# A change to a kernel

A Trainium2 kernel in raw Bass. Each change is traced through the code before it is run; then its result is given, and at the end why.

## The inputs

From the reference program:

~~~python
kernel_name = 'mk_decoder_preln_d1_seqx_r4_d495e4'
~~~

The reference program's inputs, by name, type and shape:

~~~text
x: float32 [2, 1024, 256]
ctx_1024: float32 [2, 154, 256]
fside_Bx16xSxS2_0: float32 [2, 16, 1024, 154]
mask_Bx16xSxS2_bk1: bool [2, 16, 1024, 154]
L0_attn_w_qkv: float32 [256, 768]
L0_attn_w_out: float32 [512, 256]
L0_attn_alpha: float32 [16]
L0_attn_beta: float32 [16]
L0_xattn_Wq: float32 [256, 1024]
L0_xattn_bq: float32 [1024]
L0_xattn_Wk: float32 [256, 1024]
L0_xattn_bk: float32 [1024]
L0_xattn_Wv: float32 [256, 1024]
L0_xattn_bv: float32 [1024]
L0_xattn_Wo: float32 [1024, 256]
L0_xattn_bo: float32 [256]
L0_ffn_gate_w: float32 [8, 256]
L0_ffn_gate_b: float32 [8]
L0_ffn_w1: float32 [8, 256, 352]
L0_ffn_b1: float32 [8, 352]
L0_ffn_w3: float32 [8, 256, 352]
L0_ffn_b3: float32 [8, 352]
L0_ffn_w2: float32 [8, 352, 256]
L0_ffn_b2: float32 [8, 256]
L0_ffn_sw1: float32 [256, 352]
L0_ffn_sb1: float32 [352]
L0_ffn_sw3: float32 [256, 352]
L0_ffn_sb3: float32 [352]
L0_ffn_sw2: float32 [352, 256]
L0_ffn_sb2: float32 [256]
~~~

## The kernel

This version passes the check below. Parts that the changes do not touch are left out, as marked.

~~~python
from contextlib import ExitStack
import numpy as np
import concourse.bass as bass
from concourse import mybir
ALU = mybir.AluOpType
ACT = mybir.ActivationFunctionType
AX = mybir.AxisListType
F32 = mybir.dt.float32
U8 = mybir.dt.uint8
I32 = mybir.dt.int32
U32 = mybir.dt.uint32
P = 128
B = 2
S = 1024
D = 256
N = B * S
NT = N // P
NCH = 4
CT = 512
H = 16
SK = 154
HK = 160
PW = 2 * SK
NE = 8
F = 352
MT = [(0, 128), (128, 128), (256, 96)]
BIG = 3.0e38
RG = 17 * P
NS = (2 * N + NE * (P - 1)) // P
XW = D + 1
XROWS = NE * RG + 7 * P
ZROWS = 2 * N + NE * P + 7 * P
class Engine:
    def __init__(self, sem):
        self.sem, self.count, self.items = sem, 0, []
    def do(self, fn, *waits, sig=True):
        self.items.append((waits, fn, sig))
        self.count += sig
        return (self.sem, self.count)
    def dma(self, sem, total, out, in_, *waits):
        self.items.append((waits, lambda e: e.dma_start(out, in_).then_inc(sem, 16), False))
        return (sem, total)
    def wait(self, *waits):
        self.items.append((waits, None, False))
    def play(self, eng):
        seen = {}
        for waits, fn, sig in self.items:
            for sem, value in waits:
                if seen.get(id(sem), 0) < value:
                    eng.wait_ge(sem, value)
                    seen[id(sem)] = value
            if fn is not None:
                ins = fn(eng)
                if sig:
                    ins.then_inc(self.sem, 1)
def decoder(nc, A, xs, zs, out):
    with ExitStack() as ctx:
        def sb(name, shape, dt=F32):
            return ctx.enter_context(nc.sbuf_tensor(name, shape, dt))
        sems = [0]
        def sem():
            sems[0] += 1
            return ctx.enter_context(nc.semaphore(f"s{sems[0]}"))
        pe, dve, act, pool, sp = (Engine(sem()) for _ in range(5))
        banks = [ctx.enter_context(nc.psum_tensor(f"bank{i}", [P, 512], F32)) for i in range(8)]
        freed = [()] * 8
        turn = [0]
        def bank():
            i = turn[0] % 8
            turn[0] += 1
            return i, banks[i], freed[i]
        x = sb("x", [P, NT, D])
        ident = sb("ident", [P, P])
        ones = sb("ones", [P, P])
        cst = sb("cst", [P, 2])
        xn = sb("xn", [P, 4, XW])
        xnT = sb("xnT", [P, 3, 2, CT])
        st = sb("st", [P, 4, 6])
        mv = sb("mv", [P, 4, 2])
        sd = sb("sd", [P, 4])
        rs = sb("rs", [P, 4])
        dec = sb("dec", [P, 2, 2])
        dec2 = sb("dec2", [P, 2, 2])
        carry = sb("carry", [P, 2, 8])
        wq = sb("wq", [P, 2, 1024])
        wo = sb("wo", [P, 8, D])
        bqk = sb("bqk", [P, 2, 8])
        bq8 = sb("bq8", [P, 8])
        boB = sb("boB", [P, D])
        mx = sb("mx", [P, 4, 4, H])
        gw = sb("gw", [P, 2, NE])
        gbB = sb("gbB", [P, NE])
        iot = sb("iot", [P, NE])
        eoff = sb("eoff", [P, NE])
        slot = sb("slot", [P, NS])
        tokid = sb("tokid", [P, NT, 2], I32)
        b13 = sb("b13", [P, 2, 3])
        sw1 = sb("sw1", [P, 2, F])
        sw3 = sb("sw3", [P, 2, F])
        sw2 = sb("sw2", [P, 3, D])
        hA = sb("hA", [P, 256])
        hZ = sb("hZ", [P, 3, 256])
        lg = sb("lg", [P, 4, NE])
        ga = sb("ga", [P, 4, NE])
        gm = sb("gm", [P, 4])
        o1 = sb("o1", [P, NT, NE])
        o2 = sb("o2", [P, NT, NE])
        gt = sb("gt", [P, 4, NE])
        cnt = sb("cnt", [P, 5, NE])
        posf = sb("posf", [P, 2, 4])
        pos = sb("pos", [P, NCH, 2, 4], I32)
        wsel = sb("wsel", [P, 2, NT])
        nti = sb("nti", [P, NE], I32)
        ntf = sb("ntf", [P, NE])
        end = sb("end", [P, NE])
        se = sb("se", [P, 3, NS])
        sei = sb("sei", [P, 2, NS], I32)
        prow = sb("prow", [P, NE], I32)
        KV = sb("KV", [P, 2 * 8 * PW + 2 * 3 * 8 * P])
        kbd = KV[:, 0:4928].rearrange("p (b j n) -> p b j n", b=B, j=8)
        vbd = KV[:, 4928:11072].rearrange("p (b t j n) -> p b t j n", b=B, t=3, j=8)
        eb = KV[:, 0:NE * 960]
        R3 = sb("R3", [P, 6656])
        wqkv = R3[:, 0:1536].rearrange("p (k n) -> p k n", k=2)
        wout = R3[:, 1536:2560].rearrange("p (k n) -> p k n", k=4)
        wk = R3[:, 2560:4608].rearrange("p (k n) -> p k n", k=2)
        wv = R3[:, 4608:6656].rearrange("p (k n) -> p k n", k=2)
        fs = R3[:, 0:2 * 2464].rearrange("p (s h k) -> p s h k", s=2, h=H)
        mk = R3[:, 4928:4928 + 2 * 616].bitcast(U8).rearrange("p (s h k) -> p s h k", s=2, h=H)
        sb2B = R3[:, 6160:6416]
        tri = R3[:, 6416:6544]
        ew2 = R3[:, 0:NE * 768]
        R2 = sb("R2", [P, 5120])
        ctxT = R2[:, 0:616].rearrange("p (k n) -> p k n", k=2)
        ctxV = R2[:, 616:2152].rearrange("p (k b t n) -> p k b t n", k=2, b=B, t=3)
        bvB = R2[:, 2152:3176]
        sel = R2[:, 3176:3304].rearrange("p (j n) -> p j n", j=4)
        selT = R2[0:32, 3304:3816].rearrange("p (j n) -> p j n", j=4)
        pT = R2[:, 0:3072].rearrange("p (s j t q) -> p s j t q", s=2, j=2, t=3)
        oT = R2[:, 3072:5120].rearrange("p (j q) -> p j q", j=8)
        xsl = R2[:, 0:4 * XW].rearrange("p (s n) -> p s n", s=4)
        xsT = R2[:, 1028:1540].rearrange("p (s k q) -> p s k q", s=2, k=2)
        sA = R2[:, 1540:2244].rearrange("p (s n) -> p s n", s=2)
        sZ = R2[:, 2244:2948].rearrange("p (s n) -> p s n", s=2)
        sT = R2[:, 2948:3716].rearrange("p (s m q) -> p s m q", s=2, m=3)
        cmp_ = R2[:, 4740:4740 + NS * NE].rearrange("p (s n) -> p s n", s=NS)
        sY = R2[:, 3716:4740].rearrange("p (s n) -> p s n", s=4)
        R1 = sb("R1", [P, 12800])
        qb = R1[:, 0:1024].rearrange("p (k n) -> p k n", k=2)
        kb = R1[:, 1024:2048].rearrange("p (k n) -> p k n", k=2)
        kvb = R1[:, 2048:3072].rearrange("p (k n) -> p k n", k=2)
        runs = [R1[:, a:a + 4096].rearrange("p (w j n) -> p w j n", w=2, j=4) for a in (3072, 8704)]
        tmp = R1[:, 7168:8192]
        den = R1[0:32, 8192:8704]
        qT = R1[:, 0:2048].rearrange("p (j n) -> p j n", j=8)
        att = R1[:, 2048:12288].rearrange("p (s h k) -> p s h k", s=4, h=H)
        ew13 = R1[:, 0:NE * 1408]
        zb = R1[:, 0:8192].rearrange("p (c w t n) -> p c w t n", c=NCH, w=2, t=4)
        def load(q, parts, *waits):
            s = sem()
            total = 16 * len(parts)
            for o, i in parts:
                q.dma(s, total, o, i, *waits)
            return (s, total)
        def rows(v, n):
            return v.rearrange("(a n) -> a n", a=1).broadcast_to([P, n])
        xv = A["x"].rearrange("b (t p) d -> p (b t) d", p=P)
        outv = out.rearrange("b (t p) d -> p (b t) d", p=P)
        t_x = [load(sp, [(x[:, 0:4, :], xv[:, 0:4, :])])]
        t_cst = load(act, [(ident[:, :], A["ident"]), (dec[:, :, :], A["decay"]), (cst[:, :], A["cst"]),
                           (sel, A["sel"]), (selT, A["selT"])])
        t_wqkv = load(sp, [(wqkv, A["L0_attn_w_qkv"].rearrange("(k p) n -> p k n", p=P))])
        for c in range(1, NCH):
            t_x.append(load(sp, [(x[:, 4 * c:4 * c + 4, :], xv[:, 4 * c:4 * c + 4, :])]))
        t_ctx = load(act, [(ctxT, A["ctxT"].rearrange("(k p) n -> p k n", p=P)),
                           (R2[:, 616:2152].rearrange("p (k n) -> p k n", k=2),
                            A["ctxV"].rearrange("(k p) n -> p k n", p=P)),
                           (bqk[:, :, :], A["bqk"]), (bvB, rows(A["L0_xattn_bv"], 1024))])
        t_wk = load(sp, [(wk, A["L0_xattn_Wk"].rearrange("(k p) n -> p k n", p=P))])
        t_wv = load(sp, [(wv, A["L0_xattn_Wv"].rearrange("(k p) n -> p k n", p=P))])
        t_wout = load(sp, [(wout, A["L0_attn_w_out"].rearrange("(k p) n -> p k n", p=P))])
        t_wq = load(sp, [(wq[:, :, :], A["L0_xattn_Wq"].rearrange("(k p) n -> p k n", p=P))])
        t_wo = load(sp, [(wo[:, :, :], A["L0_xattn_Wo"].rearrange("(k p) n -> p k n", p=P)),
                         (boB[:, :], rows(A["L0_xattn_bo"], D))])
        t_sm = load(sp, [(gw[:, :, :], A["gateT"]), (gbB[:, :], rows(A["L0_ffn_gate_b"], NE)),
                         (b13[:, :, :], A["b13"]),
                         (iot[:, :], A["iota"]), (eoff[:, :], A["eoff"]),
                         (slot[:, :], A["slot"]), (tokid[:, :, :], A["tokid"]),
                         (sw1[:, :, :], A["L0_ffn_sw1"].rearrange("(k p) n -> p k n", p=P)),
                         (sw3[:, :, :], A["L0_ffn_sw3"].rearrange("(k p) n -> p k n", p=P)),
                         (sw2[:, 0:2, :], A["L0_ffn_sw2"][0:256].rearrange("(k p) n -> p k n", p=P)),
                         (sw2[0:96, 2, :], A["L0_ffn_sw2"][256:352])])
        xs_sem = sem()
        xs_total = [0]
        xp_sem = sem()
        sp.dma(xp_sem, 16, xs[NE * RG:XROWS, :], A["pad"][NE * P:15 * P, :])
        t_kz = pool.do(lambda e: e.memset(kbd, 0.0))
        t_vz = pool.do(lambda e: e.memset(vbd, 0.0))
        t_on = pool.do(lambda e: e.memset(ones[:, :], 1.0))
        t_c0 = pool.do(lambda e: e.memset(cnt[:, 4, :], 0.0))
        xn_free = [()]
        ring = [0]
        xnT_free = [(), (), ()]
        def norm(c, ready):
            for i in range(4):
                t = 4 * c + i
                a = dve.do(lambda e, t=t, i=i: e.bn_stats(st[:, i, :], x[:, t, :]), *ready)
                a = dve.do(lambda e, i=i: e.bn_aggr(mv[:, i, :], st[:, i, :]), a)
            s = act.do(lambda e: e.activation(sd[:, :], mv[:, :, 1], ACT.Sqrt, bias=cst[:, 0:1]), a, t_cst)
            r = dve.do(lambda e: e.reciprocal(rs[:, :], sd[:, :]), s)
            for i in range(4):
                t = 4 * c + i
                a = dve.do(lambda e, t=t, i=i: e.tensor_scalar(xn[:, i, 0:D], x[:, t, :], mv[:, i, 0:1],
                                                                rs[:, i:i + 1], ALU.subtract, ALU.mult),
                           r, *xn_free[0])
            xn_free[0] = ()
            return a
        def turned(a):
            r = ring[0] % 3
            ring[0] += 1
            done = []
            for k in range(2):
                n, ps, fr = bank()
                for i in range(4):
                    w = pe.do(lambda e, ps=ps, i=i, k=k: e.transpose(
                        ps[:, i * P:(i + 1) * P], xn[:, i, k * P:(k + 1) * P], ident[:, :]),
                        a, t_cst, *fr, sig=(i == 3))
                g = act.do(lambda e, ps=ps, k=k, r=r: e.copy(xnT[:, r, k, :], ps[:, :]), w, *xnT_free[r])
                freed[n] = (g,)
                done.append(g)
            xn_free[0] += (w,)
            return r, tuple(done)
        t_d = act.do(lambda e: e.activation(dec2[:, :, :], dec[:, :, :], ACT.Exp, scale=-1.0), t_cst)
        t_d = dve.do(lambda e: e.tensor_scalar(dec2[:, :, :], dec2[:, :, :], 1.0, None, ALU.add), t_d)
# ... lines 235 to 242 left out
        def scan(c, rT):
            r, xT = rT
            run = runs[c % 2]
            def project(blk):
                n, ps, fr = bank()
                for k in range(2):
                    w = pe.do(lambda e, ps=ps, k=k, blk=blk: e.matmul(
                        ps[:, :], wqkv[:, k, blk * P:(blk + 1) * P], xnT[:, r, k, :],
                        start=(k == 0), stop=(k == 1)), *xT, t_wqkv, *fr, sig=(k == 1))
                return n, ps, w
            tk = {}
            for name, first, buf in (("k", 2, kb), ("q", 0, qb)):
                for blk in range(2):
                    n, ps, w = project(first + blk)
                    act.do(lambda e, ps=ps: e.activation(tmp[:, 0:512], ps[:, :], ACT.Exp), w, *tmp_free[0])
                    e2 = act.do(lambda e, ps=ps: e.activation(tmp[:, 512:1024], ps[:, :], ACT.Relu))
# ... lines 259 to 294 left out
        def mixed(c):
# ... lines 296 to 298 left out
            for j in range(4):
                w = pe.do(lambda e, ps=ps, j=j: e.matmul(ps[0:32, :], sel[:, j, :], run[:, 0, j, :],
                                                         start=(j == 0), stop=(j == 3)),
                          qk[0, j], t_cst, *fr, sig=(j == 3))
            d = dve.do(lambda e, ps=ps: e.tensor_scalar(den, ps[0:32, :], 1e-6, None, ALU.max), w, *den_free[0])
            freed[n] = (d,)
            d = dve.do(lambda e: e.reciprocal(den, den), d)
            on = []
            for j in range(4):
# ... lines 308 to 312 left out
                freed[n] = (g,)
                on.append(g)
            den_free[0] = (w,)
            for t in range(4):
                n, ps, fr = bank()
                for j in range(4):
                    w = pe.do(lambda e, ps=ps, j=j, t=t: e.matmul(
                        ps[:, 0:D], run[:, 1, j, t * P:(t + 1) * P], wout[:, j, :],
                        start=(j == 0), stop=(j == 3)), on[j], t_wout, *fr, sig=(j == 3))
                g = dve.do(lambda e, ps=ps, c=c, t=t: e.tensor_tensor(
                    x[:, 4 * c + t, :], ps[:, 0:D], x[:, 4 * c + t, :], ALU.add), w)
# ... lines 324 to 327 left out
        def context():
            t_b = dve.do(lambda e: e.tensor_scalar(bq8[:, :], bqk[:, 0, :], 0.125, None, ALU.mult), t_ctx)
            for j in range(8):
                n, ps, fr = bank()
                for k in range(2):
                    w = pe.do(lambda e, ps=ps, k=k, j=j: e.matmul(
                        ps[:, 0:2 * SK], wk[:, k, j * P:(j + 1) * P], ctxT[:, k, :], start=(k == 0), stop=(k == 1)),
                        t_ctx, t_wk, *fr, sig=(k == 1))
                for b in range(B):
                    for r in range(2):
# ... lines 338 to 342 left out
            for b in range(B):
                for t, segs in enumerate([[(0, 128, 0)], [(0, 32, 0), (32, 64, 1), (64, 128, 1)], [(0, 58, 1)]]):
                    for h in range(2):
                        n, ps, fr = bank()
                        for k in range(2):
                            w = pe.do(lambda e, ps=ps, k=k, b=b, t=t, h=h: e.matmul(
                                ps[:, :], ctxV[:, k, b, t, :], wv[:, k, h * 512:(h + 1) * 512],
                                start=(k == 0), stop=(k == 1)), t_ctx, t_wv, *fr, sig=(k == 1))
                        for lo, hi, r in segs:
                            t_v = dve.do(lambda e, ps=ps, b=b, t=t, h=h, lo=lo, hi=hi, r=r: e.tensor_tensor(
# ... lines 353 to 357 left out
            kv_done.extend([t_b, t_k, t_v, w])
        fs_sem = [sem() for _ in range(2)]
        fs_free = [(), ()]
        att_free = [()] * 4
# ... lines 362 to 364 left out
        def queries(u, rT):
# ... lines 366 to 370 left out
            for j in range(8):
                n, ps, fr = bank()
                for k in range(2):
                    w = pe.do(lambda e, ps=ps, k=k, j=j: e.matmul(
                        ps[:, 0:256], wq[:, k, j * P:(j + 1) * P], xnT[:, r, k, cols], start=(k == 0), stop=(k == 1)),
                        *xT, t_wq, *fr, sig=(k == 1))
                g = act.do(lambda e, ps=ps, j=j: e.activation(qT[:, j, :], ps[:, 0:256], ACT.Identity,
                                                              bias=bq8[:, j:j + 1], scale=0.125),
                           w, kv_done[0], *q_free[0])
                freed[n] = (g,)
            xnT_free[r] = (w,)
            return (g,)
        def fetch(t):
            s = t % 2
            sp.dma(fs_sem[s], 0, fs[:, s, :, :], A["fside"][t], *fs_free[s])
            sp.dma(fs_sem[s], 0, mk[:, s, :, :], A["mask"][t])
        def scores(u, tq):
            for t in (2 * u, 2 * u + 1):
# ... lines 389 to 418 left out
        def scaled(u):
            for t in (2 * u, 2 * u + 1):
                a4 = t % 4
                e1 = probs[t]
                g = dve.do(lambda e, a4=a4: e.reciprocal(mx[:, a4, 3, :], mx[:, a4, 2, :]), e1)
                probs[t] = pool.do(lambda e, a4=a4: e.tensor_tensor(
                    att[:, a4, :, 0:SK], att[:, a4, :, 0:SK],
                    mx[:, a4, 3, :].rearrange("p (h a) -> p h a", a=1).broadcast_to([P, H, SK]), ALU.mult), g, e1)
        pT_free = [(), ()]
        oT_free = [()]
        def values(u):
# ... lines 430 to 432 left out
            def product(jj, s, ev):
                n, ps, fr = bank()
                for i in range(2):
                    for tt, m in enumerate([128, 128, 58]):
                        w2 = pe.do(lambda e, ps=ps, i=i, tt=tt, m=m, jj=jj, s=s: e.matmul(
                            ps[:, i * 256:(i + 1) * 256], vbd[0:m, b, tt, 2 * jj + i, :], pT[0:m, s, i, tt, :],
                            start=(tt == 0), stop=(tt == 2)), *ev, kv_done[2], *fr, sig=(tt == 2))
                pT_free[s] = (w2,)
                g = dve.do(lambda e, ps=ps, jj=jj: e.tensor_copy(
                    oT[:, 2 * jj:2 * jj + 2, :], ps[:, :].rearrange("p (i q) -> p i q", i=2)), w2, *oT_free[0])
                freed[n] = (g,)
                oc.append(g)
            for jj in range(4):
                s = jj % 2
                ev = []
                n2, ps2, fr2 = bank()
                for i in range(2):
                    j = 2 * jj + i
                    n, ps, fr = bank()
                    for tt, (lo, m) in enumerate([(0, 128), (128, 128), (256, 58)]):
                        for q in range(2):
# ... lines 454 to 456 left out
                            w = pe.do(lambda e, o=o, a4=a4, j=j, lo=lo, m=m: e.transpose(
                                o, att[:, a4, 2 * j:2 * j + 2, :].rearrange("p r k -> p (r k)")[:, lo:lo + m],
                                ident[:, :]), probs[2 * u + q], *fr, *fr2, sig=(q == 1))
                        if tt == 1:
                            g = act.do(lambda e, ps=ps, s=s, i=i: e.copy(
                                pT[:, s, i, 0:2, :], ps[:, :].rearrange("p (t q) -> p t q", t=2)), w, *pT_free[s])
                            freed[n] = (g,)
                            ev.append(g)
                g = dve.do(lambda e, ps2=ps2, s=s: e.tensor_copy(
                    pT[0:58, s, :, 2, :], ps2[0:58, :].rearrange("p (i q) -> p i q", i=2)), w, *pT_free[s])
                freed[n2] = (g,)
                ev.append(g)
                if pend:
                    product(*pend)
# ... lines 471 to 474 left out
            for q in range(2):
                t = 2 * u + q
                n, ps, fr = bank()
                for j in range(8):
                    w = pe.do(lambda e, ps=ps, j=j, q=q: e.matmul(
                        ps[:, 0:D], oT[:, j, q * P:(q + 1) * P], wo[:, j, :], start=(j == 0), stop=(j == 7)),
                        oc[j // 2], t_wo, *fr, sig=(j == 7))
                g = dve.do(lambda e, ps=ps, t=t: e.tensor_tensor(x[:, t, :], ps[:, 0:D], x[:, t, :], ALU.add),
                           w, *normed[u])
# ... lines 484 to 486 left out
        def per_token(v):
            return v.rearrange("p (t a) -> p t a", a=1).broadcast_to([P, 4, NE])
        def per_expert(v):
            return v.rearrange("p (a n) -> p a n", a=1).broadcast_to([P, 4, NE])
        def dstep(fn, *waits):
            return dve.do(fn, (dve.sem, dve.count), *waits)
        x3 = {}
        added = {}
        gate_done = {}
        def third(c):
# ... lines 497 to 503 left out
            for i in range(4):
                for k in range(2):
                    w = pe.do(lambda e, ps=ps, k=k, i=i: e.matmul(
                        ps[:, NE * i:NE * i + NE], xnT[:, r, k, i * P:(i + 1) * P], gw[:, k, :],
                        start=(k == 0), stop=(k == 1)), *xT, t_sm, *fr, sig=(k == 1))
            p1, p2 = o1[:, 4 * c:4 * c + 4, :], o2[:, 4 * c:4 * c + 4, :]
            lg4 = ps[:, 0:4 * NE].rearrange("p (t n) -> p t n", t=4)
# ... lines 511 to 534 left out
        def placed(c):
# ... lines 536 to 538 left out
            pe.do(lambda e, ps=ps: e.matmul(ps[:, 0:32], tri, gt2, start=True, stop=True),
                  g, t_s2, *fr, sig=False)
            w = pe.do(lambda e, ps=ps: e.matmul(ps[:, 32:64], ones[:, :], gt2, start=True, stop=True), t_on)
            dstep(lambda e: e.tensor_copy(cnt[:, 0, :], cnt[:, 4, :]), t_c0)
# ... lines 543 to 553 left out
            for k in range(2):
# ... lines 555 to 558 left out
                for i in range(4):
                    pool.items.append(((g, ids), lambda e, i=i, k=k: e.indirect_dma_start(
                        out=xs, out_offset=bass.IndirectOffsetOnAxis(
                            ap=pos[:, c, k, i:i + 1].bitcast(U32), axis=0),
                        in_=xn[:, i, :], in_offset=None).then_inc(xs_sem, 16), False))
            xn_scattered[0] = ((xs_sem, xs_total[0]),)
            xn_free[0] += xn_scattered[0]
# ... lines 566 to 568 left out
        def shared_in(c, half):
# ... lines 570 to 572 left out
            for m, (lo, mw) in enumerate(MT):
                n, ps, fr = bank()
                for q, wm in enumerate((sw1, sw3)):
                    for k in range(2):
                        w = pe.do(lambda e, ps=ps, k=k, wm=wm, lo=lo, mw=mw, q=q: e.matmul(
                            ps[0:mw, q * 256:q * 256 + 256], wm[:, k, lo:lo + mw], xnT[:, r, k, cols],
                            start=(k == 0), stop=(k == 1)), *xT, t_sm, *fr, sig=(q == 1 and k == 1))
                a = act.do(lambda e, ps=ps, m=m, mw=mw: e.activation(
                    hA[0:mw, :], ps[0:mw, 0:256], ACT.Identity, bias=b13[0:mw, 0, m:m + 1]), w, *hA_free[0])
# ... lines 582 to 585 left out
                hA_free[0] = (g,)
                zt.append(act.do(lambda e, m=m, mw=mw: e.activation(
                    hZ[0:mw, m, :], hZ[0:mw, m, :], ACT.Silu), g))
            xnT_free[r] = (w,)
            part[c, half] = zt
        def shared_out(c, half):
            zt = part[c, half]
            for i in range(2):
                t = 4 * c + 2 * half + i
                n, ps, fr = bank()
                for m, (lo, mw) in enumerate(MT):
                    w = pe.do(lambda e, ps=ps, m=m, mw=mw, i=i: e.matmul(
                        ps[:, 0:D], hZ[0:mw, m, i * P:(i + 1) * P], sw2[0:mw, m, :],
                        start=(m == 0), stop=(m == 2)), zt[m], *fr, sig=(m == 2))
                g = dve.do(lambda e, ps=ps, t=t: e.tensor_tensor(x[:, t, :], ps[:, 0:D], x[:, t, :], ALU.add),
                           w, *added[c])
# ... lines 602 to 625 left out
        mixed(3)
        late = early + run_free[1] + den_free[0] + (kv_done[3], kv_done[2])
        t_az = pool.do(lambda e: e.memset(att[:, :, :, SK:HK], 0.0), *late)
        for i in range(4):
            att_free[i] = late + (t_az,)
        fs_free[:] = [late, late]
        pT_free[:] = [late, late]
        oT_free[0] = late
        t_s2 = load(sp, [(sb2B, rows(A["L0_ffn_sb2"], D)), (tri, A["tri"])], *late)
        fetch(0)
        fetch(1)
# ... lines 637 to 654 left out
            if u < 7:
                tq = queries(u + 1, rT)
            if u in fill:
                shared_out(*fill[u])
            if u in (2, 4, 6):
                third(u // 2 - 1)
        values(7)
        third(3)
        shared_in(2, 1)
        shared_out(2, 1)
        placed(3)
        late = att_free[3] + oT_free[0] + pT_free[0] + pT_free[1]
        ew_sem, ew2_sem = sem(), sem()
        for ex in range(NE):
            d = ew2_sem
            sp.dma(d, 0, ew2[:, ex * 768:ex * 768 + 512].rearrange("p (k n) -> p k n", k=2),
                   A["L0_ffn_w2"][ex, 0:256].rearrange("(k p) n -> p k n", p=P), *t_r3)
            sp.dma(d, 0, ew2[0:96, ex * 768 + 512:ex * 768 + 768], A["L0_ffn_w2"][ex, 256:352])
        t_ew2 = (ew2_sem, 256)
        sp.dma(ew_sem, 0, eb, A["ebias"].broadcast_to([P, NE * 960]), *late)
        for ex in range(NE):
            for q, wm in enumerate(("L0_ffn_w1", "L0_ffn_w3")):
                sp.dma(ew_sem, 0, ew13[:, ex * 1408 + q * 704:ex * 1408 + q * 704 + 704].rearrange(
                    "p (k n) -> p k n", k=2), A[wm][ex].rearrange("(k p) n -> p k n", p=P))
        t_ew = (ew_sem, 272)
        n_e = cnt[:, 4, :]
        dstep(lambda e: e.tensor_tensor(ntf[:, :], n_e, eoff[:, :], ALU.add))
        t_pr = dstep(lambda e: e.tensor_copy(prow[:, :], ntf[:, :]))
        dstep(lambda e: e.tensor_scalar(ntf[:, :], n_e, 127.0, None, ALU.add))
        dstep(lambda e: e.tensor_copy(nti[:, :], ntf[:, :]))
        dstep(lambda e: e.tensor_single_scalar(nti[:, :], nti[:, :], 7, ALU.logical_shift_right))
        dstep(lambda e: e.tensor_copy(ntf[:, :], nti[:, :]))
        dstep(lambda e: e.tensor_tensor_scan(end[:, :], ones[:, 0:NE], ntf[:, :], 0.0, ALU.mult, ALU.add))
        def by_slot(v):
            return v.rearrange("p (s a) -> p s a", a=1).broadcast_to([P, NS, NE])
        def by_end(v):
            return v.rearrange("p (a n) -> p a n", a=1).broadcast_to([P, NS, NE])
        dstep(lambda e: e.tensor_tensor(cmp_[:, :, :], by_slot(slot[:, :]), by_end(end[:, :]), ALU.is_ge))
        dstep(lambda e: e.tensor_reduce(se[:, 0, :], cmp_[:, :, :], AX.X, ALU.add))
        dstep(lambda e: e.tensor_tensor(cmp_[:, :, :], cmp_[:, :, :], by_end(end[:, :]), ALU.mult))
        dstep(lambda e: e.tensor_reduce(se[:, 1, :], cmp_[:, :, :], AX.X, ALU.max))
        dstep(lambda e: e.tensor_tensor(se[:, 1, :], slot[:, :], se[:, 1, :], ALU.subtract))
        dstep(lambda e: e.tensor_scalar(se[:, 1, :], se[:, 1, :], float(P), None, ALU.mult))
        dstep(lambda e: e.scalar_tensor_tensor(out=se[:, 1, :], in0=se[:, 0, :], scalar=float(RG), in1=se[:, 1, :],
                                               op0=ALU.mult, op1=ALU.add))
        dstep(lambda e: e.tensor_scalar(se[:, 0, :], se[:, 0, :], float(NE - 1), None, ALU.min))
        t_sl = dstep(lambda e: e.tensor_copy(sei[:, :, :], se[:, 0:2, :]))
        shared_in(3, 0)
        shared_out(3, 0)
        shared_in(3, 1)
        shared_out(3, 1)
        def pad(ex):
            def go(e):
                v = e.value_load(prow[0:1, ex:ex + 1], min_val=ex * RG, max_val=ex * RG + N)
                return e.dma_start(xs[bass.ds(v, P), :], A["pad"][ex * P:(ex + 1) * P, :]).then_inc(xp_sem, 16)
            return go
        for ex in range(NE):
            sp.items.append(((t_pr,), pad(ex), False))
        t_xs = (xs_sem, xs_total[0])
        t_xp = (xp_sem, 16 + 16 * NE)
        xl_sem = [sem() for _ in range(4)]
        z_sem = sem()
        z_total = [0]
        xsl_free = [late] * 4
        xsT_free = [late] * 2
        sA_free = [late] * 2
        sT_free = [late] * 2
        sY_free = [late] * 4
        w_reg, b_reg = {}, {}
        def read(s):
            def go(e):
                v = e.value_load(sei[0:1, 1, s:s + 1], min_val=0, max_val=XROWS - P)
                return e.dma_start(xsl[:, s % 4, :], xs[bass.ds(v, P), :]).then_inc(xl_sem[s % 4], 16)
            sp.items.append(((t_sl, t_xs, t_xp, *xsl_free[s % 4]), go, False))
            return (xl_sem[s % 4], 16 * (s // 4 + 1))
        hid = {}
        def first(s):
            tx = read(s)
            i2 = s % 2
            n, ps, fr = bank()
            for k in range(2):
                w = pe.do(lambda e, ps=ps, k=k: e.transpose(ps[:, k * P:(k + 1) * P],
                                                            xsl[:, s % 4, k * P:(k + 1) * P], ident[:, :]),
                          tx, *fr, sig=(k == 1))
            g = act.do(lambda e, ps=ps: e.copy(xsT[:, i2, :, :], ps[:, 0:256].rearrange("p (k q) -> p k q", k=2)),
                       w, *xsT_free[i2])
            freed[n] = (g,)
            def pick(e):
                w_reg[s] = e.value_load(sei[0:1, 0, s:s + 1], min_val=0, max_val=NE - 1)
            def pickb(e):
                b_reg[s] = e.value_load(sei[0:1, 0, s:s + 1], min_val=0, max_val=NE - 1)
            pe.items.append(((t_sl,), pick, False))
            dve.items.append(((t_sl,), pickb, False))
            ws = []
            for q in range(2):
                n, ps, fr = bank()
                for k in range(2):
                    w = pe.do(lambda e, ps=ps, k=k, q=q: e.matmul(
                        ps[:, 0:F], xsT[:, i2, k, :], ew13[:, bass.ds(w_reg[s] * 1408 + q * 704 + k * F, F)],
                        start=(k == 0), stop=(k == 1)), g, t_ew, *fr, sig=(k == 1))
                ws.append((n, ps, w))
            xsT_free[i2] = (w,)
            n, ps, w = ws[0]
            a = dve.do(lambda e, ps=ps: e.tensor_tensor(sA[:, i2, :], ps[:, 0:F], eb[:, bass.ds(b_reg[s] * 960, F)],
                                                        ALU.add), w, t_ew, *sA_free[i2])
            freed[n] = (a,)
            n, ps, w = ws[1]
            z = dve.do(lambda e, ps=ps: e.tensor_tensor(sZ[:, i2, :], ps[:, 0:F],
                                                        eb[:, bass.ds(b_reg[s] * 960 + F, F)], ALU.add), w)
            freed[n] = (z,)
            z = dve.do(lambda e: e.tensor_tensor(sZ[:, i2, :], sZ[:, i2, :], sA[:, i2, :], ALU.mult), a, z)
            hid[s] = act.do(lambda e: e.activation(sZ[:, i2, :], sZ[:, i2, :], ACT.Silu), z)
        def second(s):
            i2 = s % 2
            n, ps, fr = bank()
            for m, (lo, mw) in enumerate(MT):
                w = pe.do(lambda e, ps=ps, m=m, lo=lo, mw=mw: e.transpose(
                    ps[0:mw, m * P:(m + 1) * P], sZ[:, i2, lo:lo + mw], ident[:, :]), hid[s], *fr, sig=(m == 2))
            sA_free[i2] = (w,)
            act.do(lambda e, ps=ps: e.copy(sT[:, i2, 0:2, :], ps[:, 0:256].rearrange("p (m q) -> p m q", m=2)),
                   w, *sT_free[i2])
            g = act.do(lambda e, ps=ps: e.copy(sT[0:96, i2, 2, :], ps[0:96, 256:384]))
            freed[n] = (g,)
            n, ps, fr = bank()
            for m, (lo, mw) in enumerate(MT):
                w = pe.do(lambda e, ps=ps, m=m, mw=mw: e.matmul(
                    ps[:, 0:D], sT[0:mw, i2, m, :], ew2[0:mw, bass.ds(w_reg[s] * 768 + m * D, D)],
                    start=(m == 0), stop=(m == 2)), g, t_ew2, *fr, sig=(m == 2))
            sT_free[i2] = (w,)
            g = dve.do(lambda e, ps=ps: e.tensor_tensor(sY[:, s % 4, :], ps[:, 0:D],
                                                        eb[:, bass.ds(b_reg[s] * 960 + 2 * F, D)], ALU.add),
                       w, *sY_free[s % 4])
            freed[n] = (g,)
            pool.items.append(((g,), lambda e: e.indirect_dma_start(
                out=zs, out_offset=bass.IndirectOffsetOnAxis(ap=xsl[:, s % 4, D:D + 1].bitcast(U32), axis=0),
                in_=sY[:, s % 4, :], in_offset=None).then_inc(zr_sem[s % 4], 16), False))
            done = (zr_sem[s % 4], 16 * (s // 4 + 1))
            sY_free[s % 4] = (done,)
            xsl_free[s % 4] = (done,)
            return w
        zr_sem = [sem() for _ in range(4)]
        for s in range(NS + 1):
            if s < NS:
                first(s)
            if s >= 1:
                w = second(s - 1)
        all_z = tuple((zr_sem[i], 16 * len(range(i, NS, 4))) for i in range(4))
        zv = zs[0:2 * N, :].rearrange("(w c t p) n -> p c w t n", w=2, c=NCH, p=P)
        o_sem = sem()
        for c in range(NCH):
            zc = sem()
            for k in range(2):
                sp.dma(zc, 32, zb[:, c, k, :, :], zv[:, c, k, :, :], w, *all_z)
            for i in range(4):
                t = 4 * c + i
                for k in range(2):
                    g = dve.do(lambda e, t=t, k=k, i=i, c=c: e.scalar_tensor_tensor(
                        out=x[:, t, :], in0=zb[:, c, k, i, :], scalar=wsel[:, k, t:t + 1], in1=x[:, t, :],
                        op0=ALU.mult, op1=ALU.add), (zc, 32), *([(dve.sem, dve.count)] if k else [t_x[c]]))
            act.dma(o_sem, 0, outv[:, 4 * c:4 * c + 4, :], x[:, 4 * c:4 * c + 4, :], g)
        act.wait((o_sem, 16 * NCH))
        block = ctx.enter_context(nc.Block())
        @block.sync
        def _(eng):
            sp.play(eng)
        @block.scalar
        def _(eng):
            act.play(eng)
        @block.gpsimd
        def _(eng):
            pool.play(eng)
        @block.vector
        def _(eng):
            dve.play(eng)
        @block.tensor
        def _(eng):
            pe.play(eng)
def layout(inputs):
    a = {k: np.ascontiguousarray(v) for k, v in inputs.items()}
    o = {k: a[k] for k in ("x", "L0_attn_w_qkv", "L0_attn_w_out", "L0_xattn_Wq", "L0_xattn_Wk", "L0_xattn_Wv",
                           "L0_xattn_Wo", "L0_xattn_bv", "L0_xattn_bo", "L0_ffn_gate_b", "L0_ffn_w1", "L0_ffn_w3",
                           "L0_ffn_w2", "L0_ffn_sw1", "L0_ffn_sw3", "L0_ffn_sw2", "L0_ffn_sb2")}
    ctx = a["ctx_1024"]
    o["ctxT"] = np.ascontiguousarray(ctx.reshape(B * SK, D).T)
    cv = np.zeros((D, B, 3, P), ctx.dtype)
    for b in range(B):
        t = ctx[b].T
        cv[:, b, 0, :] = t[:, 0:128]
        cv[:, b, 1, 0:26] = t[:, 128:154]
        cv[:, b, 1, 32:128] = t[:, 0:96]
        cv[:, b, 2, 0:58] = t[:, 96:154]
    o["ctxV"] = cv.reshape(D, B * 3 * P)
    o["fside"] = np.ascontiguousarray(
        a["fside_Bx16xSxS2_0"].reshape(B, H, 8, P, SK).transpose(0, 2, 3, 1, 4)).reshape(NT, P, H, SK)
    o["mask"] = np.ascontiguousarray(
        a["mask_Bx16xSxS2_bk1"].reshape(B, H, 8, P, SK).transpose(0, 2, 3, 1, 4)).reshape(NT, P, H, SK)
    ab = np.stack([a["L0_attn_alpha"], a["L0_attn_beta"]])
    o["decay"] = np.ascontiguousarray(np.repeat(ab, 16, axis=1).reshape(2, 2, P).transpose(2, 0, 1))
    bqk = np.stack([a["L0_xattn_bq"], a["L0_xattn_bk"]])
    o["bqk"] = np.ascontiguousarray(bqk.reshape(2, 8, P).transpose(2, 0, 1))
    o["gateT"] = np.ascontiguousarray(a["L0_ffn_gate_w"].T.reshape(2, P, NE).transpose(1, 0, 2))
    b13 = np.zeros((2, 384), np.float32)
    b13[0, 0:F], b13[1, 0:F] = a["L0_ffn_sb1"], a["L0_ffn_sb3"]
    o["b13"] = np.ascontiguousarray(b13.reshape(2, 3, P).transpose(2, 0, 1))
    sel = np.zeros((P, 4, 32), np.float32)
    for j in range(4):
# ... lines 861 to 863 left out
    o["selT"] = np.ascontiguousarray(sel.transpose(2, 1, 0))
    o["ident"] = np.eye(P, dtype=np.float32)
    o["cst"] = np.full((P, 2), 1e-5, np.float32)
    o["tri"] = np.triu(np.ones((P, P), np.float32), 1)
    o["eoff"] = np.tile(np.arange(NE).astype(np.float32) * RG, (P, 1))
    o["slot"] = np.tile(np.arange(NS).astype(np.float32), (P, 1))
    tok = np.arange(N, dtype=np.int32).reshape(NT, P).T
    o["tokid"] = np.ascontiguousarray(np.stack([tok, tok + N], 2))
    pad = np.zeros((15 * P, XW), np.float32)
    pad.view(np.int32)[:, D] = 2 * N + np.arange(15 * P, dtype=np.int32)
    o["pad"] = pad
# ... lines 875 to 877 left out
    o["iota"] = np.tile(np.arange(8, 0, -1).astype(np.float32), (P, 1))
    return o
def kernel(**inputs):
    import concourse.bacc as _bacc
    from concourse.bass_utils import run_bass_kernel_spmd as _run
    nc = _bacc.Bacc("TRN2", target_bir_lowering=False, num_devices=1)
    arrays, aps = {}, {}
    for name, a in layout(inputs).items():
        arrays[f"in_{name}_dram"] = a
        aps[name] = nc.dram_tensor(f"in_{name}_dram", a.shape, mybir.dt.from_np(a.dtype), kind="ExternalInput").ap()
    out = nc.dram_tensor("out_0_dram", (B, S, D), F32, kind="ExternalOutput").ap()
    xs = nc.dram_tensor("xs_dram", (XROWS, XW), F32, kind="Internal").ap()
    zs = nc.dram_tensor("zs_dram", (ZROWS, D), F32, kind="Internal").ap()
    decoder(nc, aps, xs, zs, out)
    r = _run(nc, [arrays], core_ids=[0])
    return r.results[0]["out_0_dram"]
~~~

## The check

Each version is built for the chip and then run in the instruction-level simulator with its race detector on. The run must end, and the outputs must be finite and agree with the reference within bounds. A version can fail by a data race, a semaphore race, a deadlock, NaN or inf, wrong values, a read of memory that it has not written, or a refusal by the build. The simulator fills memory that was never written with NaN and refuses most reads of bytes that still belong to an earlier tile.

## Change 1, to the kernel above

~~~diff
--- before.py
+++ after.py
@@ -138,13 +138,12 @@
         selT = R2[0:32, 3304:3816].rearrange("p (j n) -> p j n", j=4)
         pT = R2[:, 0:3072].rearrange("p (s j t q) -> p s j t q", s=2, j=2, t=3)
         oT = R2[:, 3072:5120].rearrange("p (j q) -> p j q", j=8)
-        xsl = R2[:, 0:4 * XW].rearrange("p (s n) -> p s n", s=4)
-        xsT = R2[:, 1028:1540].rearrange("p (s k q) -> p s k q", s=2, k=2)
-        sA = R2[:, 1540:2244].rearrange("p (s n) -> p s n", s=2)
-        sZ = R2[:, 2244:2948].rearrange("p (s n) -> p s n", s=2)
-        sT = R2[:, 2948:3716].rearrange("p (s m q) -> p s m q", s=2, m=3)
-        cmp_ = R2[:, 4740:4740 + NS * NE].rearrange("p (s n) -> p s n", s=NS)
-        sY = R2[:, 3716:4740].rearrange("p (s n) -> p s n", s=4)
+        xsl = R2[:, 0:6 * XW].rearrange("p (s n) -> p s n", s=6)
+        xsT = R2[:, 1542:2054].rearrange("p (s k q) -> p s k q", s=2, k=2)
+        sA = R2[:, 2054:2758].rearrange("p (s n) -> p s n", s=2)
+        sZ = R2[:, 2758:3462].rearrange("p (s n) -> p s n", s=2)
+        sT = R2[:, 3462:4230].rearrange("p (s m q) -> p s m q", s=2, m=3)
+        cmp_ = R2[:, 4230:4230 + NS * NE].rearrange("p (s n) -> p s n", s=NS)
         R1 = sb("R1", [P, 12800])
         qb = R1[:, 0:1024].rearrange("p (k n) -> p k n", k=2)
         kb = R1[:, 1024:2048].rearrange("p (k n) -> p k n", k=2)
@@ -155,6 +154,7 @@
         qT = R1[:, 0:2048].rearrange("p (j n) -> p j n", j=8)
         att = R1[:, 2048:12288].rearrange("p (s h k) -> p s h k", s=4, h=H)
         ew13 = R1[:, 0:NE * 1408]
+        sY = R1[:, 11264:12288].rearrange("p (s n) -> p s n", s=4)
         zb = R1[:, 0:8192].rearrange("p (c w t n) -> p c w t n", c=NCH, w=2, t=4)
         def load(q, parts, *waits):
             s = sem()
@@ -712,33 +712,33 @@
             sp.items.append(((t_pr,), pad(ex), False))
         t_xs = (xs_sem, xs_total[0])
         t_xp = (xp_sem, 16 + 16 * NE)
-        xl_sem = [sem() for _ in range(4)]
-        z_sem = sem()
-        z_total = [0]
-        xsl_free = [late] * 4
+        xl_sem = [sem() for _ in range(6)]
+        zr_sem = [sem() for _ in range(4)]
+        xsl_free = [late] * 6
         xsT_free = [late] * 2
         sA_free = [late] * 2
         sT_free = [late] * 2
         sY_free = [late] * 4
         w_reg, b_reg = {}, {}
+        flip, hid, hidT = {}, {}, {}
         def read(s):
             def go(e):
                 v = e.value_load(sei[0:1, 1, s:s + 1], min_val=0, max_val=XROWS - P)
-                return e.dma_start(xsl[:, s % 4, :], xs[bass.ds(v, P), :]).then_inc(xl_sem[s % 4], 16)
-            sp.items.append(((t_sl, t_xs, t_xp, *xsl_free[s % 4]), go, False))
-            return (xl_sem[s % 4], 16 * (s // 4 + 1))
-        hid = {}
-        def first(s):
-            tx = read(s)
+                return e.dma_start(xsl[:, s % 6, :], xs[bass.ds(v, P), :]).then_inc(xl_sem[s % 6], 16)
+            sp.items.append(((t_sl, t_xs, t_xp, *xsl_free[s % 6]), go, False))
+        def rows_turned(s):
             i2 = s % 2
             n, ps, fr = bank()
             for k in range(2):
                 w = pe.do(lambda e, ps=ps, k=k: e.transpose(ps[:, k * P:(k + 1) * P],
-                                                            xsl[:, s % 4, k * P:(k + 1) * P], ident[:, :]),
-                          tx, *fr, sig=(k == 1))
+                                                            xsl[:, s % 6, k * P:(k + 1) * P], ident[:, :]),
+                          (xl_sem[s % 6], 16 * (s // 6 + 1)), *fr, sig=(k == 1))
             g = act.do(lambda e, ps=ps: e.copy(xsT[:, i2, :, :], ps[:, 0:256].rearrange("p (k q) -> p k q", k=2)),
                        w, *xsT_free[i2])
             freed[n] = (g,)
+            flip[s] = g
+        def hidden(s):
+            i2 = s % 2
             def pick(e):
                 w_reg[s] = e.value_load(sei[0:1, 0, s:s + 1], min_val=0, max_val=NE - 1)
             def pickb(e):
@@ -751,7 +751,7 @@
                 for k in range(2):
                     w = pe.do(lambda e, ps=ps, k=k, q=q: e.matmul(
                         ps[:, 0:F], xsT[:, i2, k, :], ew13[:, bass.ds(w_reg[s] * 1408 + q * 704 + k * F, F)],
-                        start=(k == 0), stop=(k == 1)), g, t_ew, *fr, sig=(k == 1))
+                        start=(k == 0), stop=(k == 1)), flip[s], t_ew, *fr, sig=(k == 1))
                 ws.append((n, ps, w))
             xsT_free[i2] = (w,)
             n, ps, w = ws[0]
@@ -764,7 +764,7 @@
             freed[n] = (z,)
             z = dve.do(lambda e: e.tensor_tensor(sZ[:, i2, :], sZ[:, i2, :], sA[:, i2, :], ALU.mult), a, z)
             hid[s] = act.do(lambda e: e.activation(sZ[:, i2, :], sZ[:, i2, :], ACT.Silu), z)
-        def second(s):
+        def hidden_turned(s):
             i2 = s % 2
             n, ps, fr = bank()
             for m, (lo, mw) in enumerate(MT):
@@ -775,29 +775,40 @@
                    w, *sT_free[i2])
             g = act.do(lambda e, ps=ps: e.copy(sT[0:96, i2, 2, :], ps[0:96, 256:384]))
             freed[n] = (g,)
+            hidT[s] = g
+        def results(s):
+            i2 = s % 2
             n, ps, fr = bank()
             for m, (lo, mw) in enumerate(MT):
                 w = pe.do(lambda e, ps=ps, m=m, mw=mw: e.matmul(
                     ps[:, 0:D], sT[0:mw, i2, m, :], ew2[0:mw, bass.ds(w_reg[s] * 768 + m * D, D)],
-                    start=(m == 0), stop=(m == 2)), g, t_ew2, *fr, sig=(m == 2))
+                    start=(m == 0), stop=(m == 2)), hidT[s], t_ew2, *fr, sig=(m == 2))
             sT_free[i2] = (w,)
             g = dve.do(lambda e, ps=ps: e.tensor_tensor(sY[:, s % 4, :], ps[:, 0:D],
                                                         eb[:, bass.ds(b_reg[s] * 960 + 2 * F, D)], ALU.add),
                        w, *sY_free[s % 4])
             freed[n] = (g,)
             pool.items.append(((g,), lambda e: e.indirect_dma_start(
-                out=zs, out_offset=bass.IndirectOffsetOnAxis(ap=xsl[:, s % 4, D:D + 1].bitcast(U32), axis=0),
+                out=zs, out_offset=bass.IndirectOffsetOnAxis(ap=xsl[:, s % 6, D:D + 1].bitcast(U32), axis=0),
                 in_=sY[:, s % 4, :], in_offset=None).then_inc(zr_sem[s % 4], 16), False))
             done = (zr_sem[s % 4], 16 * (s // 4 + 1))
             sY_free[s % 4] = (done,)
-            xsl_free[s % 4] = (done,)
+            xsl_free[s % 6] = (done,)
             return w
-        zr_sem = [sem() for _ in range(4)]
-        for s in range(NS + 1):
+        for s in range(4):
+            read(s)
+        rows_turned(0)
+        for s in range(NS + 2):
+            if s + 1 < NS:
+                rows_turned(s + 1)
             if s < NS:
-                first(s)
-            if s >= 1:
-                w = second(s - 1)
+                hidden(s)
+            if 1 <= s <= NS:
+                hidden_turned(s - 1)
+            if s >= 2:
+                w = results(s - 2)
+            if s + 4 < NS:
+                read(s + 4)
         all_z = tuple((zr_sem[i], 16 * len(range(i, NS, 4))) for i in range(4))
         zv = zs[0:2 * N, :].rearrange("(w c t p) n -> p c w t n", w=2, c=NCH, p=P)
         o_sem = sem()
~~~

### Trace

1. Hunks in order.
- R2 views: `xsl` grows to 6 slots at 0:1542, `xsT` 1542:2054, `sA` 2054:2758, `sZ` 2758:3462, `sT` 3462:4230, `cmp_` from 4230; `sY` leaves R2.
- R1 view: `sY = R1[:, 11264:12288]`.
- Setup: `xl_sem` has 6 entries, `z_sem`/`z_total` go, `zr_sem` is made earlier, `xsl_free` has 6 entries; `flip`, `hidT` are new.
- `read` uses `s % 6` and returns nothing; `first` splits into `rows_turned` and `hidden`, with the wait on `flip[s]`.
- `second` splits into `hidden_turned` and `results`, joined by `hidT[s]`; the scatter index is at `s % 6`.
- Driver: four reads up front, `rows_turned(0)`, then `NS + 2` trips with results two trips behind.

2. Sizes. NS = (4096 + 1016) // 128 = 39. xsl 6*257 = 1542; xsT +512 = 2054; sA +704 = 2758; sZ +704 = 3462; sT +768 = 4230; cmp_ 39*8 = 312 ends at 4542, under 5120. The views are disjoint. In R1, ew13 ends at 8*1408 = 11264, exactly where sY starts; sY ends at 12288 of 12800. The largest dynamic ew13 read is 7*1408 + 704 + 352 + 352 = 11264, so it stops short of sY. No tensor grew, so no space sum is needed.

3. Does the first write of sY in R1 meet older data? Columns 11264:12288 lie in `att` slot 3, which starts at 2048 + 3*2560 = 9728. That slot's last user is t = 15 in `values(7)`. `sY_free = [late] * 4`, and `late` holds `att_free[3]`. The line that sets `att_free[3]` is left out, but the printed ew13 load into the same slot rests on that very token. Moreover the first `results(0)` waits on a PE matmul, which follows the `values(7)` transposes on PE, and the skill page says matmuls start and complete in program order. No open access remains there.

4. Does the moved `cmp_` overwrite oT too early? Its columns 4230:4542 are oT j = 4 and 5. The `dstep` lines wait on DVE's own count only. The last oT readers are the `wo` matmuls; after each, DVE runs `x[:, t, :], ps[:, 0:D]...ADD` with wait `w`, signalled at j == 7. Both q trips of u = 7 precede `cmp_` in DVE program order, so PE has finished with oT. Closed by that `w`.

5. First writes of the other R2 views. xsl slots 0 to 5 wait `xsl_free = [late] * 6` on SP; xsT and sT wait `late` on ACT; sA waits `late` on DVE. sZ has no wait of its own, but follows the sA add on the same queue. `late` contains both `pT_free` entries and `oT_free`, which cover 0:5120. sZ and sT cross into oT's columns, and that token is in the tuple.

6. xsl reuse, by hand. Preamble: reads 0..3 to slots 0..3. Trip 0 ends with read(4), slot 4; trip 1 with read(5), slot 5; both carry `late`. Trip 2 calls `results(0)`, setting `xsl_free[0] = (zr_sem[0], 16)`, then read(6) into slot 0 carries it. Trip 20: `results(18)` frees slot 0 with (zr_sem[2], 80), then read(24) takes slot 0. Trip 34: read(38), slot 2, after results(32), slot 2. Does the scatter token also cover the PE transposes of that slot? Scatter waits the sY add, which waits the results matmul, which waits hidT, hid, then the matmuls on `flip[s]`, whose ACT copy waited on the transposes. Covered, and the scatter's own read of column D is covered directly.

7. Semaphore values. `rows_turned(6)` waits (xl_sem[0], 32); read(6) is issued only after scatter 0, hence after read 0 landed, so two reads never share a semaphore in flight. For zr_sem[0]: scatter 4 is issued after `results(4)`, whose DVE write waits (zr_sem[0], 16). So 16 can be met only by scatter 0, even when SP looks late and sees 32. Totals: range(0,39,4) has 10 entries, 160; range(3,39,4) has 9, 144; scatter 38 gives zr_sem[2] 16*10 = 160. These agree with `all_z`.

8. Two-slot buffers under the new depth.
- xsT: trip s writes slot (s+1)%2; `xsT_free` was set by `hidden(s-1)` in trip s-1. Trip 1: rows_turned(2) waits hidden(0). Good.
- sA/sZ: hidden(2) in trip 2 waits `sA_free[0]` from hidden_turned(0) in trip 1, the sZ transposes; those follow the Silu and the multiply that read sA.
- sT: hidden_turned(2) in trip 3 precedes results(1), and needs results(0), run in trip 2. Its `sT_free[0]` is already set.
- sY: results(4) waits scatter 0.
Each token is assigned in an earlier trip than its use.

9. Trips at the edges. rows_turned(38) at s = 37, hidden(38) at 38, hidden_turned(38) at 39, results(38) at 40; the loop runs 0..40. `w` is therefore the last PE matmul, and the zb loads into R1 0:8192 wait on it and on `all_z`, after every ew13 read.

10. Banks. A trip takes 1 + 2 + 1 + 1 = 5 of 8. Each function sets `freed[n]` to the reader of that bank before any later call could wrap to it; hidden takes two at once and frees both before returning. The two ACT copies of hidden_turned read one bank, and the token is the second copy on the FIFO queue. No PSUM overlap appears.

11. Can the queues lock? PE order is turn s+1, hidden s, turn hidden s-1, results s-2; ACT is copy s+1, Silu s, copies s-1; DVE is adds s, add s-2. Every wait names an instruction built earlier in the program, and read(s+1) is queued by trip s-3 or the preamble, so no cycle forms. SP read(s+4) waits only on scatter s-2.

12. Registers. `w_reg[s]` and `b_reg[s]` are now loaded in `hidden(s)` and used two trips later, so three live per engine rather than two; loads come before uses on the same engine. Allocation belongs to the builder, and one more live value is small. Lambdas bind `s` and `i2` as function parameters, so late playing keeps the right numbers. Printed code no longer names z_sem.

13. Weighing: no fault was found. The riskiest new access is sY inside old att slot 3 beside ew13, closed by `sY_free = [late] * 4` and the 11264 boundary; next is read(s+4) into the slot of s-2, closed by `xsl_free[s % 6] = (done,)` just before it. The forecast is a pass.

Verdict before the run: it passes the check (chance of passing: 88 in 100).

### Result

The version passed the check.

## Why change 1 passed

A near version failed with a data race:

~~~text
RaceCondition: Single-core race (core 0)
WRITE(R2) without proper synchronization with prior op WRITE(R2) that updates s26 to 16, but this WRITE only waited on s26 >= 0. Both are SDMA packets (numbered per (queue, engine) ring, over the whole run, in the order their producers registered them): prior is packets on HWDGE queue of SP (qSPDynamicHW) engines 0,1,2,3,4,5,6,7,8,9,10,11,12,13,14,15 (#98 on engine 0); current is packets on HWDGE queue of SP (qSPDynamicHW) engines 0,1,2,3,4,5,6,7,8,9,10,11,12,13,14,15 (#104 on engine 0): same ring (engine 0), but no packet from #98 up to (not including) #104 carries DMB or WB, and a bit on the [cut]
[cut]
~~~

From that version to this one:

~~~diff
--- before.py
+++ after.py
@@ -800,6 +800,4 @@
         rows_turned(0)
         for s in range(NS + 2):
-            if s + 4 < NS:
-                read(s + 4)
             if s + 1 < NS:
                 rows_turned(s + 1)
@@ -810,4 +808,6 @@
             if s >= 2:
                 w = results(s - 2)
+            if s + 4 < NS:
+                read(s + 4)
         all_z = tuple((zr_sem[i], 16 * len(range(i, NS, 4))) for i in range(4))
         zv = zs[0:2 * N, :].rearrange("(w c t p) n -> p c w t n", w=2, c=NCH, p=P)
~~~

The place most likely to break is the refill of an `xsl` slot. Slot (s+4) % 6 is slot (s-2) % 6, so `read(s + 4)` overwrites the rows that `results(s - 2)` scatters by, through column D.

The protection is `xsl_free[s % 6] = (done,)` in `results`. `read` copies that tuple into its waits when it is called, so the call must come after `results(s - 2)`. In this version it does. In trip 2, `results(0)` stores (zr_sem[0], 16), and read 6 then carries it. Scatter 0 follows read 0, its transposes and its matmuls through the waits in between, so that one wait covers them all.

The near version called `read(s + 4)` at the top of the trip. There `xsl_free[0]` still held `late` when read 6 was built, reads 7 to 11 found `late` in their slots too, and from read 12 on the token was one generation old. Nothing ordered read 6 after read 0. The message shows two writes to R2 on the SP queue, packets #98 and #104, six apart on engine 0, the second having waited only for `s26 >= 0`. They are likely reads 0 and 6.

Deciding rule: waits are captured when the call is made (code), and one queue does not order a DMA's write after an earlier DMA's write (the Trainium skill, "DMA: Bandwidth & Descriptors"; the message agrees).

The trace in hindsight. The forecast was right. Step 6 decided it: it ran trip 2, in which `results(0)` sets the token before read(6) takes it; step 7 added that read 0 has landed by then.

Step 11 is false in "SP read(s+4) waits only on scatter s-2": the tuple is `t_sl, t_xs, t_xp, *xsl_free[s % 6]`, and for reads 4 and 5 the last part is `late`, with no scatter. Step 12 is wrong to call `i2` a function parameter: it is a local that each call sets with `i2 = s % 2`, so its conclusion stands.

Step 3 leaned partly on the left-out line that sets `att_free[3]`. Step 12 left register allocation to the builder. The pass settles both doubts for the build and the simulator; a run on a chip is not run.

To carry over. When a prefetch is moved within a software-pipelined loop whose waits are copied from a free-list at call time, check that the call that stores the slot's release comes before the call that refills it, since one queue does not order a DMA's write after an earlier DMA's write.
